# A change to a kernel

A Trainium2 kernel in Tile. Each change is traced through the code before it is run; then its result is given, and at the end why.

## The inputs

From the reference program:

~~~python
kernel_name = 'mk_adj_resnorm_d1_adj_512_9267eb'
def setup_inputs(seed: int = 0):
    np.random.seed(seed)
    _w = jnp.asarray
    def _rec_inputs():
        import jax
        import jax.numpy as jnp
        _gk = jax.random.key(seed)
        x = -0.0002928 + 1 * jax.random.normal(jax.random.fold_in(_gk, 1), (16, 1024, 512), jnp.float32)
        _w = (1.0 + jnp.arange(1024, dtype=jnp.float32)) ** -0.5
        _w = _w / _w.mean()
        _pij = jnp.clip(0.00390625 * _w[:, None] * _w[None, :], 0.0, 1.0)
        _a = jax.random.uniform(jax.random.fold_in(_gk, 2), (1024, 1024)) < _pij
        _af = _a.astype(jnp.float32)
        adj = _af
        return x, adj
    x, adj = _rec_inputs()
    def _L0_gnn_setup():
        import jax, jax.numpy as jnp
        import numpy as np
        B, N, D, H = (4, 2048, 512, 8)
        HD = D // H
        key = jax.random.key(seed)
        ks = jax.random.split(key, 10)
        x = jax.random.normal(ks[0], (B, N, D), dtype=jnp.float32)
        adj = (jax.random.uniform(ks[1], (N, N)) < 0.1).astype(jnp.float32)
        s = 1.0 / np.sqrt(D)
        Wq = jax.random.normal(ks[2], (D, D), dtype=jnp.float32) * s
        Wk = jax.random.normal(ks[3], (D, D), dtype=jnp.float32) * s
        Wv = jax.random.normal(ks[4], (D, D), dtype=jnp.float32) * s
        Wo = jax.random.normal(ks[5], (D, D), dtype=jnp.float32) * s
        bq = jnp.zeros((D,), jnp.float32)
        bk = jnp.zeros((D,), jnp.float32)
        bv = jnp.zeros((D,), jnp.float32)
        bo = jnp.zeros((D,), jnp.float32)
        return {'x': x, 'adj': adj, 'Wq': Wq, 'bq': bq, 'Wk': Wk, 'bk': bk, 'Wv': Wv, 'bv': bv, 'Wo': Wo, 'bo': bo}
    _L0_gnn_all = _L0_gnn_setup()
    _L0_gnn_in = {k: v for k, v in _L0_gnn_all.items() if k in ('Wq', 'bq', 'Wk', 'bk', 'Wv', 'bv', 'Wo', 'bo', )}
    del _L0_gnn_all
    return {
        "x": x,
        "adj": adj,
        "L0_gnn_Wq": _L0_gnn_in["Wq"],
        "L0_gnn_bq": _L0_gnn_in["bq"],
        "L0_gnn_Wk": _L0_gnn_in["Wk"],
        "L0_gnn_bk": _L0_gnn_in["bk"],
        "L0_gnn_Wv": _L0_gnn_in["Wv"],
        "L0_gnn_bv": _L0_gnn_in["bv"],
        "L0_gnn_Wo": _L0_gnn_in["Wo"],
        "L0_gnn_bo": _L0_gnn_in["bo"],
    }
~~~

## The kernel

This version passes the check below. Parts that the changes do not touch are left out, as marked.

~~~python
from contextlib import ExitStack
import concourse.bass as bass
# ... lines 3 to 8 stand in the diff
BF16 = mybir.dt.bfloat16
I32 = mybir.dt.int32
AF = mybir.ActivationFunctionType
OP = mybir.AluOpType
AX = mybir.AxisListType
# ... lines 14 to 25 stand in the diff
AHEAD_LAST = 11
# ... lines 27 to 33 stand in the diff
LEAD_SHARE = 3.45
LAST_SHARE = 3.0
P = 128
def tile_general(tc, ident, W, wk, wv, bias_qk, bo_bc, x, adj, out):
    nc = tc.nc
    B, N, D = x.shape
    HD = D // HEADS
    NPAIR = D // P
    NT = N // P
    HALF = N // 2
    scale = 1.0 / HD ** 0.5
    with tc.tile_pool(name="gwork", bufs=1) as work, tc.tile_pool(name="gsmall", bufs=2) as small, \
            tc.tile_pool(name="gpsum", bufs=1, space=bass.MemoryType.PSUM) as psum:
        W = dict(W)
        for name, w in (("k", wk), ("v", wv)):
            W[name] = work.tile([P, NPAIR, D], F32, name=f"g_w{name}")
# ... lines 50 to 52 left out
        with tc.For_i(0, B, 1) as b:
            xs = work.tile([P, NT, D], F32, name="g_x")
            nc.sync.dma_start(xs, x[ds(b, 1), :, :].rearrange("o (t p) d -> p (o t) d", p=P))
            xT = work.tile([P, NPAIR, N], F32, name="g_xT")
            for c in range(NPAIR):
                p = psum.tile([P, 2, HALF], F32, tag="g_big", name=f"g_pxT_{c}", bufs=3)
                for t in range(NT):
                    nc.tensor.transpose(p[:, t // 4, ts(t % 4, P)], xs[:, t, ts(c, P)], ident)
                nc.vector.tensor_copy(xT[:, c, :], p.rearrange("p a n -> p (a n)"))
            v = work.tile([P, NT, D], F32, name="g_v")
            for t in range(NT):
                p = psum.tile([P, 2, HALF], F32, tag="g_big", name=f"g_pv_{t}", bufs=3)
                for c in range(NPAIR):
                    nc.tensor.matmul(p[:, 0, :], xT[:, c, ts(t, P)], W["v"][:, c, :], start=(c == 0), stop=(c == NPAIR - 1))
                nc.scalar.copy(v[:, t, :], p[:, 0, :])
            oT = work.tile([P, NPAIR, N], F32, name="g_oT")
            for hp in range(NPAIR):
# ... lines 70 to 86 left out
                for qt in range(NT):
# ... lines 88 to 91 left out
                    for h in range(2):
# ... lines 93 to 99 left out
                        nc.vector.tensor_tensor_reduce(
                            out=e, in0=sc.rearrange("p a n -> p (a n)"), in1=m,
                            scale=-1.0, scalar=3.0e38, op0=OP.add, op1=OP.min, accum_out=st[:, 0:1],
# ... lines 103 to 148 left out
):
    nc = tc.nc
    B, N, D = x.shape
    HD = D // HEADS
    NPAIR = D // P
    NT = N // P
    HALF = N // 2
    HD2 = D // 2
    scale = 1.0 / HD ** 0.5
# ... lines 158 to 162 left out
    const = ctx.enter_context(tc.tile_pool(name="const", bufs=1))
    ident = const.tile([P, P], F32, name="ident")
    make_identity(nc, ident)
    W = {}
    for name in "qo":
        W[name] = const.tile([P, NPAIR, D], F32, name=f"w{name}")
    bias_qk = const.tile([P, 2 * NPAIR], F32, name="bias_qk")
    bo_bc = const.tile([P, D], F32, name="bo_bc")
    flag = const.tile([1, 1], I32, name="flag")
    def broadcast(t, v):
        nc.scalar.dma_start(t, bass.AP(tensor=v.tensor, offset=v.offset, ap=[[0, P], [1, D]]))
    def load_w(t, w):
        nc.scalar.dma_start(t, w.rearrange("(c p) e -> p c e", p=P))
    with ExitStack() as main:
        one = main.enter_context(tc.tile_pool(name="one", bufs=1))
        work = main.enter_context(tc.tile_pool(name="work", bufs=1))
        small = main.enter_context(tc.tile_pool(name="small", bufs=4))
        psum = main.enter_context(tc.tile_pool(name="psum", bufs=1, space=bass.MemoryType.PSUM))
        dram = main.enter_context(tc.tile_pool(name="dram", bufs=1, space=bass.MemoryType.DRAM))
        def fill_psum(name):
            return psum.tile([P, HALF], F32, tag="fill", name=name, bufs=4)
        neg_half = one.tile([P, 1], F32, name="neg_half")
        nc.gpsimd.memset(neg_half, -0.5)
        neg_one = one.tile([P, 1], F32, name="neg_one")
        nc.gpsimd.memset(neg_one, -1.0)
        mean = one.tile([P, 1], F32, name="mean")
        nc.gpsimd.memset(mean, 1.0 / N)
        place = one.tile([P, N], F32, name="place")
        nc.gpsimd.iota(place, pattern=[[1, N]], base=1, channel_multiplier=0, allow_small_or_imprecise_dtypes=True)
        placed = one.tile([P, max(BLOCKS)], F32, name="placed")
        nc.gpsimd.iota(placed, pattern=[[P, max(BLOCKS)]], base=1, channel_multiplier=1, allow_small_or_imprecise_dtypes=True)
        query = one.tile([P, NT], F32, name="query")
        nc.gpsimd.iota(query, pattern=[[P, NT]], base=0, channel_multiplier=1, allow_small_or_imprecise_dtypes=True)
        before = one.tile([P, P], F32, name="before")
# ... lines 197 to 203 stand in the diff
        key_row = one.tile([P, NB], I32, name="key_row")
# ... lines 205 to 213 stand in the diff
        bias_rows = one.tile([2 * NPAIR, P], F32, name="bias_rows")
        bv_rows = one.tile([NPAIR, P], F32, name="bv_rows")
        def loads():
            load_w(W["q"], wq)
            broadcast(bq_bc, bq)
            nc.vector.tensor_scalar(bq_bc, bq_bc, scale, None, op0=OP.mult)
            yield
            B12[0] = work.tile([P, 2, D], F32, tag="kv", name="b12", bufs=5)
            load_w(B11, wk[0:HD2, :])
            load_w(B21, wk[HD2:D, :])
            load_w(B12[0], wv[0:HD2, :])
            load_w(B22, wv[HD2:D, :])
            for _ in range(3):
                yield
            load_w(W["o"], wo)
            for i in range(ROWS):
                nc.scalar.dma_start(kv_rows[i][N:N + 1, 0:D], zero)
            nc.vector.tensor_scalar(before, place[:, 0:P], -1.0, query[:, 0:1], op0=OP.add, op1=OP.is_gt)
            yield
            nc.vector.tensor_tensor(T1, B12[0], B11, op=OP.subtract)
            yield
            nc.vector.tensor_tensor(T2, B22, T1, op=OP.subtract)
            yield
            nc.vector.tensor_tensor(T3, B22, B12[0], op=OP.subtract)
            nc.vector.tensor_tensor(T4, B21, T2, op=OP.subtract)
            yield
            broadcast(bo_bc, bo)
            nc.scalar.dma_start(bias_rows[0:NPAIR, :], bq.rearrange("(c p) -> c p", p=P))
# ... lines 242 to 254 stand in the diff
            nc.tensor.transpose(pb[:, 2 * NPAIR:3 * NPAIR], bv_rows, ident[:NPAIR, :NPAIR])
            yield
# ... lines 257 to 263 stand in the diff
            for c in range(NPAIR):
                nc.tensor.matmul(pb, bvb[:, c, :], W["o"][:, c, :], start=(c == 0), stop=(c == NPAIR - 1))
            yield
            nc.vector.tensor_tensor(bo_bc, pb, bo_bc, op=OP.add)
        now, plan, rest, urgent = [0], {}, {}, []
        def later(k, fn):
# ... lines 270 to 279 stand in the diff
            nc.gpsimd.tensor_tensor(v, a, place[:, 0:N], op=OP.mult)
            st = small.tile([P, 4], F32, name="est")
# ... lines 282 to 291 stand in the diff
                if r < J // 8 - 1:
                    nc.vector.scalar_tensor_tensor(
                        v, v, kl[:, r * 8 + 7:r * 8 + 8], v, op0=OP.is_lt, op1=OP.mult
                    )
                    yield
            nc.vector.tensor_scalar(off, kl[:, 0:1], 0.0, N + 1.0, op0=OP.is_le, op1=OP.mult)
            nc.vector.tensor_tensor(kl[:, 0:1], kl[:, 0:1], off, op=OP.add)
            rows, missing = kr[:, 0:K], absent[:, own[t]:own[t] + K]
            nc.vector.tensor_scalar(rows, kl[:, 0:K], -1.0, float(N), op0=OP.add, op1=OP.min)
            nc.vector.tensor_scalar(missing, rows, 0.0, None, op0=OP.is_lt)
            yield
            nc.vector.scalar_tensor_tensor(
# ... lines 304 to 317 stand in the diff
                check[:, NT + t:NT + t + 1], deg, float(K - J), lim, op0=OP.add, op1=OP.max
            )
            of = work.tile([P, max(BLOCKS) * P], F32, tag="of", name=f"of_{t}", bufs=1)
            o, span = of[:, 0:nb * P], place[:, 0:nb * P]
            nc.vector.tensor_scalar(o, span, off, None, op0=OP.is_gt)
            nc.vector.scalar_tensor_tensor(o, span, end, o, op0=OP.is_le, op1=OP.mult)
            yield
            step = min(nb, HALF // (J + 2))
            assert step * J <= D
            for i0 in range(0, nb, step):
                n = min(step, nb - i0)
                g0 = first[t] + i0
                pg = fill_psum(f"pe_{t}_{i0}")
                g = pg[:, 0:n * (J + 2)].rearrange("p (n j) -> p n j", n=n)
                for i in range(n):
                    nc.tensor.matmul(g[:, i, :], of[:, ts(i0 + i, P)], kl, start=True, stop=True)
                yield
                e = small.tile([P, 2, n], F32, tag=f"ee{n}", name=f"ee_{t}_{i0}", bufs=2)
                m = work.tile([P, D], F32, tag="qk", name=f"em_{t}_{i0}", bufs=2)[:, 0:n * J].rearrange("p (n j) -> p n j", n=n)
                nc.vector.tensor_tensor(e[:, 0, :], placed[:, i0:i0 + n], g[:, :, J], op=OP.subtract)
                nc.vector.tensor_tensor(
                    m, place[:, None, 0:J].to_broadcast([P, n, J]), e[:, 0, :, None].to_broadcast([P, n, J]),
                    op=OP.is_equal,
                )
                nc.vector.tensor_tensor(m, g[:, :, 0:J], m, op=OP.mult)
                nc.vector.tensor_reduce(e[:, 1, :], m, axis=AX.X, op=OP.add)
                nc.vector.tensor_scalar(e[:, 1, :], e[:, 1, :], -1.0, None, op0=OP.add)
                nc.vector.tensor_scalar(e[:, 0, :], e[:, 1, :], 0.0, NO_ROW, op0=OP.is_lt, op1=OP.mult)
                nc.vector.tensor_tensor(key_row[:, g0:g0 + n], e[:, 1, :], e[:, 0, :], op=OP.max)
                nc.vector.tensor_copy(query_row[:, g0:g0 + n], g[:, :, J + 1])
            for i0 in range(0, nb, 4):
                n = min(4, nb - i0)
                pt = fill_psum(f"pof_{t}_{i0}")
                for i in range(n):
                    nc.tensor.transpose(pt[:, ts(i, P)], of[:, ts(i0 + i, P)], ident)
                yield
# ... lines 354 to 359 stand in the diff
            if b < B:
                X[b, t] = work.tile([P, D], F32, tag="x", name=f"x_{b}_{t}", bufs=3)
                nc.sync.dma_start(X[b, t], x[b, ds(t * P, P), :])
        def transpose_x(b, t):
            def pe():
                xs = X.pop((b, t))
                p = fill_psum(f"pxT_{b}_{t}")
                for c in range(NPAIR):
                    nc.tensor.transpose(p[:, ts(c, P)], xs[:, ts(c, P)], ident)
                def out():
                    XT[b, t] = work.tile([P, D], F32, tag="xT", name=f"xT_{b}_{t}", bufs=4)
                    nc.scalar.copy(XT[b, t], p)
                    n = b * NT + t + 3
                    load_x(n // NT, n % NT)
                    if t % 2 and (b, t) != (0, 1):
                        later(1, combine)
                def combine():
                    s = [work.tile([P, HD2], F32, tag=f"s{i}", name=f"s{i}_{b}_{t}", bufs=1 + i // 4) for i in (1, 2, 3, 4)]
                    x0, x1 = XT[b, t - 1], XT[b, t]
                    nc.vector.tensor_tensor(s[0], x1[:, 0:HD2], x1[:, HD2:D], op=OP.add)
                    nc.vector.tensor_tensor(s[2], x0[:, 0:HD2], x1[:, 0:HD2], op=OP.subtract)
                    nc.vector.tensor_tensor(s[1], s[0], x0[:, 0:HD2], op=OP.subtract)
                    nc.vector.tensor_tensor(s[3], x0[:, HD2:D], s[1], op=OP.subtract)
                    SX[b, t // 2] = s
                later(1, out)
            return [(TRANSPOSE, pe, None)]
        def product(name, lhs, w, out):
            def unit(c):
                if c == 0:
                    PS[name] = fill_psum(name)
                p = PS[name]
                nc.tensor.matmul(p, lhs()[:, ts(c, P)], w[:, c, :], start=(c == 0), stop=(c == NPAIR - 1))
                if c == NPAIR - 1:
                    del PS[name]
                    later(1, lambda: out(p))
# ... lines 395 to 404 stand in the diff
            def new_kv(i):
                KV[b, tt[i]] = work.tile([P, 2 * D], F32, tag="kv", name=f"kv_{b}_{tt[i]}", bufs=5)
                return KV[b, tt[i]]
            def out_q(i, p):
                assert gathered[0] >= NB * (b - ROWS + 1)
                q = work.tile([P, D], F32, tag="q", name=f"q_{b}_{tt[i]}", bufs=2)
                nc.vector.scalar_tensor_tensor(q, p, scale, bq_bc, op0=OP.mult, op1=OP.add)
                later(1, lambda: nc.sync.dma_start(q_rows[b % ROWS][ds(tt[i] * P, P), :], q))
                later_last(1, lambda: norm(b, tt[i], 0, q))
            def out_k(i, p):
                kv = new_kv(i)
                nc.scalar.copy(kv[:, 0:D], p)
                later_last(1, lambda: norm(b, tt[i], 1, kv[:, 0:D]))
            def out_v(i, p):
                nc.scalar.copy(KV[b, tt[i]][:, D:], p)
                send(i)
            def send(i):
                kv = KV[b, tt[i]]
                later(1, lambda: nc.sync.dma_start(kv_rows[b % ROWS][ds(tt[i] * P, P), :], kv))
                R["sent"] = R.get("sent", 0) + 1
                if R["sent"] == 2:
                    later(1, add_v)
                    if j == NT // 2 - 1:
                        later(2, lambda: urgent.append(mean_pe))
            def add_v():
                kv = [KV.pop((b, t))[:, D:] for t in tt]
                if j == 0:
                    VSUM[b] = work.tile([P, D], F32, tag="vsum", name=f"vsum_{b}", bufs=1)
                    nc.vector.tensor_tensor(VSUM[b], kv[0], kv[1], op=OP.add)
                else:
                    for v in kv:
                        nc.vector.tensor_tensor(VSUM[b], VSUM[b], v, op=OP.add)
            def mean_pe():
                p = fill_psum(f"pm_{b}")
                nc.tensor.matmul(p[0:1, :], mean, VSUM.pop(b), start=True, stop=True)
                def out():
# ... lines 441 to 444 left out
                    nrm = NRM.pop(b)
# ... lines 446 to 488 left out
            def temp(name):
                R[name] = work.tile([P, D], F32, tag=name, name=f"{name}_{b}_{j}", bufs=1)
                return R[name]
            def out_e():
                nc.scalar.copy(temp("e"), R["x"])
            def out_w():
                nc.vector.tensor_tensor(temp("w"), R["p6"], R["e"], op=OP.add)
            def out_g():
                nc.vector.tensor_tensor(temp("g"), R["p7"], R["w"], op=OP.add)
            def out_k1():
                kv = KV[b, tt[1]]
                nc.vector.tensor_tensor(kv[:, 0:D], R["p4"], R["g"], op=OP.add)
                send(1)
                later_last(1, lambda: norm(b, tt[1], 1, kv[:, 0:D]))
            def out_v1():
                nc.vector.tensor_tensor(new_kv(1)[:, D:], R["z"], R["g"], op=OP.add)
                R["v1"] = True
            def out_v0():
                nc.vector.tensor_tensor(KV[b, tt[0]][:, D:], R["z"], R["w"], op=OP.add)
# ... lines 508 to 510 left out
            units = []
            units += unit("x", lambda: a(0, 0), B11, True, out_e, None)
            units += unit("p6", s(2), T2, True, out_w, None)
            units += q0
            units += unit("x", lambda: a(0, 1), B21, False, lambda: out_k(0, R["x"]), "e")
            units += unit("p7", s(3), T3, True, out_g, None)
            units += xt
            units += unit("z", s(1), T1, True, out_v1, None)
            units += q1
            units += unit("p4", lambda: a(1, 1), T4, True, out_k1, None)
# ... lines 521 to 537 stand in the diff
                OT.pop((b, t))
                y = Y[b, t]
                st = small.tile([P, 5], F32, name="stats", bufs=6)
                if (b, t) not in biased:
                    nc.vector.tensor_tensor(y, p, y, op=OP.add)
                nc.vector.scalar_tensor_tensor(
                    y, p if (b, t) in biased else bo_bc, 1.0, y, op0=OP.mult, op1=OP.add, accum_out=st[:, 0:1]
                )
                def centre():
                    nc.vector.tensor_scalar(st[:, 1:2], st[:, 0:1], -1.0 / D, None, op0=OP.mult)
                def spread():
                    sq = work.tile([P, D], F32, tag="ysq", name=f"ysq_{b}_{t}", bufs=1)
                    nc.scalar.activation(sq, y, AF.Square, bias=st[:, 1:2], accum_out=st[:, 2:3])
                def variance():
                    nc.vector.tensor_scalar(st[:, 2:3], st[:, 2:3], 1.0 / D, EPS, op0=OP.mult, op1=OP.add)
                    nc.gpsimd.tensor_tensor(st[:, 3:4], st[:, 2:3], neg_half, op=OP.pow)
                def shift():
# ... lines 555 to 579 stand in the diff
                g = first[t] + i - OWN[t]
                tag, bufs = ("qg", QG_BUFS) if fronts or i % 2 else ("xT", 4)
                QG[n] = work.tile([P, D], F32, tag=tag, name=f"qg_{n}", bufs=bufs)
                nc.gpsimd.indirect_dma_start(
                    out=QG[n], out_offset=None, in_=q_rows[b % ROWS],
                    in_offset=bass.IndirectOffsetOnAxis(ap=query_row[:, g:g + 1], axis=0),
                )
            tag, bufs = ("kvg", KG_BUFS) if fronts or n % 5 % 2 == 0 else ("kv", 5)
            KG[n] = work.tile([P, 2 * D], F32, tag=tag, name=f"kvg_{n}", bufs=bufs)
            nc.gpsimd.indirect_dma_start(
                out=KG[n], out_offset=None, in_=kv_rows[b % ROWS],
                in_offset=bass.IndirectOffsetOnAxis(ap=key_row[:, g:g + 1], axis=0),
                bounds_check=N, oob_is_err=False,
# ... lines 593 to 595 left out
        def products(n):
            b, t, i = blocks[n]
            if i < OWN[t]:
                q = QT[b, t] if i < OWN[t] - 1 else QT.pop((b, t))
            else:
                q = QG.pop(n)
            QK[n] = work.tile([P, D], F32, tag="qk", name=f"qk_{n}", bufs=2)
            nc.vector.tensor_tensor(QK[n], q, KG[n][:, 0:D], op=OP.mult)
        def scores(n):
            S[n] = small.tile([P, HEADS], F32, tag="s", name=f"s_{n}", bufs=4)
            nc.vector.tensor_reduce(S[n], QK.pop(n).rearrange("p (h d) -> p h d", d=HD), axis=AX.X, op=OP.add)
        def exponentials(n):
            b, t, i = blocks[n]
            if i == 0:
                PV[n] = work.tile([P, D + HEADS], F32, tag="pv0", name=f"pv_{n}", bufs=2)
            else:
                PV[n] = work.tile([P, D + HEADS], F32, tag="pv", name=f"pv_{n}", bufs=PV_BUFS)
            bias = absent[:, own[t] + i:own[t] + i + 1] if i < OWN[t] else 0.0
# ... lines 614 to 620 stand in the diff
                for h in range(HEADS):
                    nc.scalar.activation(
                        pv[:, ts(h, HD)], v[:, ds(D + h * HD, HD)], AF.Copy, scale=pv[:, D + h:D + h + 1]
                    )
                return
            nc.vector.tensor_tensor(
                pv[:, 0:D].rearrange("p (h d) -> p h d", d=HD),
                v[:, D:].rearrange("p (h d) -> p h d", d=HD),
                pv[:, D:, None].to_broadcast([P, HEADS, HD]), op=OP.mult,
            )
        def add_own(n):
            b, t, i = blocks[n]
            pv = PV.pop(n)
            if i == 0:
                PV[b, t] = pv
            else:
                nc.vector.tensor_tensor(PV[b, t], PV[b, t], pv, op=OP.add)
        def add_up(n):
            b, t, i = blocks[n]
            i -= OWN[t]
            if i == 0:
                PSUM[b, t] = psum.tile([P, 2, HALF], F32, tag="sum", name=f"sum_{b}_{t}", bufs=1)
            m, pv = sums[:, first[t] + i, :], PV.pop(n)
            kw = dict(start=(i == 0), stop=(i == BLOCKS[t] - 1))
# ... lines 645 to 661 stand in the diff
                    nc.tensor.transpose(p[:, ts(c, P)], o[:, ts(c, P)], ident)
                def out():
                    OT[b, t] = work.tile([P, D], F32, tag="oT", name=f"oT_{b}_{t}", bufs=LAZY + 2)
                    nc.scalar.copy(OT[b, t], p)
                    if b * NT + t in SPILL:
                        later(1, lambda: nc.sync.dma_start(spill[b * NT + t - SPILL[0]], OT.pop((b, t))))
                        spilled.append((b, t))
                    else:
                        later(1, lambda: done.append((b, t)))
                later(1, out)
            later(1, lambda: urgent.append(transpose))
            if not fronts:
                coming.append((b, t))
        def guard():
            g = small.tile([P, 4], F32, name="g")
            for i in range(2):
                nc.vector.tensor_reduce(g[:, i:i + 1], gmax[:, ts(i, B)], axis=AX.X, op=OP.max)
            nc.vector.tensor_reduce(g[:, 2:3], check, axis=AX.X, op=OP.max)
            nc.vector.tensor_copy(g[:, 3:4], bk_norm)
            yield
            pg = fill_psum("pgt")
            nc.tensor.transpose(pg[0:4, 0:P], g, ident)
            yield
            m = small.tile([4, 1], F32, name="gm")
            nc.vector.tensor_reduce(m, pg[0:4, 0:P], axis=AX.X, op=OP.max)
            yield
            pg = fill_psum("pgt2")
            nc.tensor.transpose(pg[0:1, 0:4], m, ident[0:4, 0:4])
            yield
            r = small.tile([1, 8], F32, name="r")
            nc.vector.tensor_copy(r[:, 0:4], pg[0:1, 0:4])
            yield
            yield
            half = neg_half[0:1, 0:1]
            for i in (0, 1, 3):
                nc.gpsimd.tensor_scalar(r[:, i:i + 1], r[:, i:i + 1], 1e-30, None, op0=OP.max)
                nc.gpsimd.tensor_tensor(r[:, 4 + i:5 + i], r[:, i:i + 1], half, op=OP.pow)
                nc.gpsimd.tensor_tensor(r[:, i:i + 1], r[:, i:i + 1], r[:, 4 + i:5 + i], op=OP.mult)
            yield
            yield
            yield
            nc.vector.tensor_tensor(r[:, 4:5], r[:, 1:2], r[:, 3:4], op=OP.add)
            nc.vector.tensor_tensor(r[:, 4:5], r[:, 4:5], r[:, 0:1], op=OP.mult)
            nc.vector.tensor_scalar(r[:, 4:5], r[:, 4:5], LIMIT, None, op0=OP.is_le)
# ... lines 706 to 721 stand in the diff
            for b in range(B):
                for j in range(NT // 2):
                    fronts += pair(b, j)
            fronts_time = sum(u[0] for u in fronts)
            batch_time = fronts_time / B
            finishing, last_finish, reloads, last_reload = [], -LEAD_IN, 0, 0
            fronts_end = (B - 1) * NB - EARLY - 3
            credit = 0.0
            for t in range(3):
                load_x(0, t)
            n = -LEAD_IN
            while n < total or plan or rest or urgent or done or finishing or spilled:
# ... lines 734 to 736 left out
                elif n >= SPILL[0] // NT * NB + NB:
                    share = sum(u[0] for u in fronts) / max(fronts_end - n, 1) + NS * SUM / NB if fronts else LAST_SHARE
                elif n % NB == 0:
                    left = sum(u[0] for u in fronts)
                    goal = fronts_time - (n // NB + 2 + EARLY / NB) * batch_time
                    share = (max(0.0, left - goal) + NT * NPAIR * PRODUCT + NS * SUM) / NB
# ... lines 743 to 746 left out
                while gathered[0] < min(n + (AHEAD if fronts else AHEAD_LAST) + 1, total) and blocks[gathered[0]][0] in set_up:
# ... lines 748 to 751 left out
                if 0 <= n < total and blocks[n][2] < OWN[blocks[n][1]]:
# ... lines 753 to 757 left out
                for fn in plan.pop(n, ()):
                    fn()
                if 0 <= n + 2 < total and by_act(n + 2):
                    weigh(n + 2)
                for fn in rest.pop(n, ()):
                    fn()
                credit += share
                if 0 <= n < total and blocks[n][2] >= OWN[blocks[n][1]]:
                    add_up(n)
                    credit -= SUM
                for tile_done in done[:0 if fronts and len(done) < LAZY else 1 if fronts else 2] + coming:
# ... lines 769 to 775 stand in the diff
                while credit > 0 or urgent:
                    if urgent and not (first_unit and fronts):
                        urgent.pop(0)()
                        continue
                    if not finishing and len(done) > (LAZY if fronts else 0) and n > loaded.get(done[0], n) and n > last_finish + 1:
                        finishing = finish(*done.pop(0))
                        last_finish = n
                    units = finishing or fronts
                    if not units:
                        if urgent:
                            urgent.pop(0)()
# ... lines 787 to 789 left out
                    if ready and not ready():
                        if urgent:
                            urgent.pop(0)()
# ... lines 793 to 799 left out
                preps += prep.pop(n, [])
                preps = [g for g in preps if next(g, True) is None]
# ... lines 802 to 805 left out
    with tc.If(word > 0):
        tile_general(tc, ident, W, wk, wv, bias_qk, bo_bc, x, adj, out)
_INS = ['x', 'adj', 'L0_gnn_Wq', 'L0_gnn_bq', 'L0_gnn_Wk', 'L0_gnn_bk', 'L0_gnn_Wv', 'L0_gnn_bv', 'L0_gnn_Wo', 'L0_gnn_bo']
_OUTS = [((16, 1024, 512), 'float32')]
def kernel(**inputs):
# ... lines 811 to 817 left out
    for name in _INS:
        a = _np.ascontiguousarray(inputs[name])
        arrays[f"in_{name}_dram"] = a
        args.append(nc.dram_tensor(f"in_{name}_dram", a.shape, _mybir.dt.from_np(a.dtype), kind="ExternalInput").ap())
    for i, (shape, dtype) in enumerate(_OUTS):
        dt = _mybir.dt.from_np(_np.dtype(dtype))
        args.append(nc.dram_tensor(f"out_{i}_dram", shape, dt, kind="ExternalOutput").ap())
# ... lines 825 to 829 left out
~~~

## The check

Each version is built for the chip and then run in the instruction-level simulator with its race detector on. The run must end, and the outputs must be finite and agree with the reference within bounds. A version can fail by a data race, a semaphore race, a deadlock, NaN or inf, wrong values, a read of memory that it has not written, or a refusal by the build. The simulator fills memory that was never written with NaN and refuses most reads of bytes that still belong to an earlier tile. Tile gives a tile its slot at its first write; tiles of one tag take their slots in the order in which the code first writes them, while other ready work may be reordered; a deadlock over slots is found when the kernel is built.

## Change 1, to the kernel above

~~~diff
--- before.py
+++ after.py
@@ -3,6 +3,7 @@
 import concourse.tile as tile
 from concourse import mybir
 from concourse.bass import ds, ts
+from concourse.bass_types import dram_disjoint_views
 from concourse.masks import make_identity
 from concourse._compat import with_exitstack
 F32 = mybir.dt.float32
@@ -14,12 +15,12 @@
 HEADS = 8
 EPS = 1e-5
 NEG = 1e9
-LIMIT = 28.0
-OWN = (7, 3, 3, 1, 1, 2, 2, 2)
-BLOCKS = (5, 2, 1, 2, 2, 1, 1, 1)
-DEGREE = (80, 16, 16, 16, 16, 16, 16, 16)
+LIMIT = 31.0
+OWN = (1, 2, 2, 3, 4, 5, 5, 7)
+BLOCKS = (0, 0, 0, 0, 0, 0, 1, 5)
+DEGREE = (8, 8, 8, 8, 8, 8, 16, 80)
 AHEAD = 8
-KG_BUFS, QG_BUFS, QT_BUFS, PV_BUFS = 8, 4, 3, 5
+KG_BUFS, QG_BUFS, QT_BUFS, PV_BUFS, Y_BUFS = 8, 4, 4, 5, 5
 NO_ROW = 65536.0
 LAZY = 2
 SPILL = range(102, 112)
@@ -27,7 +28,7 @@
 ROWS = 3
 EARLY = 11
 LEAD_IN = 34
-EDGES_FROM = (-33, -30, -18, -14, -10, -5, 0, 5)
+EDGES_FROM = (-14, -13, -12, -10, -8, -4, -6, -9)
 PRODUCT = 0.86
 SUM = 0.87
 TRANSPOSE = 0.44
@@ -197,7 +198,7 @@
         bq_bc = one.tile([P, D], F32, name="bq_bc")
         bk_norm = one.tile([P, 1], F32, name="bk_norm")
         B11, B21, B22, T1, T2, T3, T4 = (
-            one.tile([P, 2, D], F32, name=name) for name in ("b11", "b21", "b22", "t1", "t2", "t3", "t4")
+            work.tile([P, 2, D], F32, tag=name, name=name, bufs=1) for name in ("b11", "b21", "b22", "t1", "t2", "t3", "t4")
         )
         B12 = [None]
         sums = one.tile([P, NS, P], F32, name="sums")
@@ -205,9 +206,17 @@
         query_row = one.tile([P, NS], I32, name="query_row")
         absent = one.tile([P, NB - NS], F32, name="absent")
         check = one.tile([P, 2 * NT], F32, name="check")
+        asked, ranked = (one.tile([P, NT, 2], F32, name=name) for name in ("asked", "ranked"))
+        key, rank = (one.tile([P, NT], F32, name=name) for name in ("key", "rank"))
+        rank_row, asked_row = (one.tile([P, NT], I32, name=name) for name in ("rank_row", "asked_row"))
+        ADJ = []
         gmax = one.tile([P, 2 * B], F32, name="gmax")
         kv_rows = [dram.tile([N + 1, 2 * D], F32, name=f"kv_rows_{i}") for i in range(ROWS)]
         q_rows = [dram.tile([N, D], F32, name=f"q_rows_{i}") for i in range(ROWS)]
+        order = dram.tile([N, 2], F32, name="order")
+        order_views = dram_disjoint_views(order, NT)
+        out_views = dram_disjoint_views(out, B * NT)
+        x_rows = x.rearrange("b n d -> (b n) d")
         spill = [dram.tile([P, D], F32, name=f"spill_{i}") for i in range(len(SPILL))]
         zero = work.tile([1, D], F32, tag="q", name="zero", bufs=2)
         nc.gpsimd.memset(zero, 0.0)
@@ -242,13 +251,13 @@
             nc.scalar.dma_start(bias_rows[NPAIR:, :], bk.rearrange("(c p) -> c p", p=P))
             nc.scalar.dma_start(bv_rows, bv.rearrange("(c p) -> c p", p=P))
         def bias_setup():
-            bk_bc = work.tile([P, D], F32, tag="y", name="bk_bc", bufs=4)
+            bk_bc = work.tile([P, D], F32, tag="y", name="bk_bc", bufs=Y_BUFS)
             broadcast(bk_bc, bk)
             yield
-            n8 = small.tile([P, HEADS], F32, name="bk_norms")
+            n4 = small.tile([P, NPAIR], F32, name="bk_norms")
             nc.vector.tensor_tensor(bk_bc, bk_bc, bk_bc, op=OP.mult)
-            nc.vector.tensor_reduce(n8, bk_bc.rearrange("p (h d) -> p h d", d=HD), axis=AX.X, op=OP.add)
-            nc.vector.tensor_reduce(bk_norm, n8, axis=AX.X, op=OP.max)
+            nc.vector.tensor_reduce(n4, bk_bc.rearrange("p (h d) -> p h d", d=P), axis=AX.X, op=OP.add)
+            nc.vector.tensor_reduce(bk_norm, n4, axis=AX.X, op=OP.max)
             yield
             pb = fill_psum("pb")
             nc.tensor.transpose(pb[:, 0:2 * NPAIR], bias_rows, ident[:2 * NPAIR, :2 * NPAIR])
@@ -257,7 +266,7 @@
             nc.vector.tensor_copy(bias_qk, pb[:, 0:2 * NPAIR])
             bv_col = one.tile([P, NPAIR], F32, name="bv_col")
             nc.vector.tensor_copy(bv_col, pb[:, 2 * NPAIR:3 * NPAIR])
-            bvb = work.tile([P, NPAIR, P], F32, tag="y", name="bvb", bufs=4)
+            bvb = work.tile([P, NPAIR, P], F32, tag="y", name="bvb", bufs=Y_BUFS)
             nc.vector.tensor_copy(bvb, bv_col[:, :, None].to_broadcast([P, NPAIR, P]))
             yield
             pb = fill_psum("pb3")
@@ -270,10 +279,66 @@
             plan.setdefault(now[0] + k, []).append(fn)
         def later_last(k, fn):
             rest.setdefault(now[0] + k, []).append(fn)
+        def ranks():
+            for _ in range(2):
+                yield
+            for t in range(NT):
+                ADJ.append(work.tile([P, N], F32, tag="kvg", name=f"adj_{t}", bufs=KG_BUFS))
+                nc.gpsimd.dma_start(ADJ[t], adj[ds(t * P, P), :])
+            zeros = small.tile([P, 2 * NT], F32, name="order_first", bufs=1)
+            nc.gpsimd.memset(zeros, 0.0)
+            nc.gpsimd.dma_start(order.rearrange("(p t) c -> p (t c)", p=P), zeros)
+            nc.vector.tensor_copy(asked[:, :, 0], query)
+            for _ in range(4):
+                yield
+            for t in range(NT):
+                nc.scalar.activation(ADJ[t], ADJ[t], AF.Copy, accum_out=asked[:, t, 1:2])
+                if t % 2:
+                    yield
+            nc.vector.scalar_tensor_tensor(key, asked[:, :, 1], float(N), query, op0=OP.mult, op1=OP.add)
+            keys = work.tile([P, N], F32, tag="kv", name="keys", bufs=5)
+            nc.vector.tensor_copy(keys.rearrange("p (t q) -> p t q", t=NT), key[:, :, None].to_broadcast([P, NT, P]))
+            yield
+            pk = [fill_psum(f"pkeys_{i}") for i in range(2)]
+            for t in range(NT):
+                nc.tensor.matmul(pk[t // 4][:, ts(t % 4, P)], keys[:, ts(t, P)], ident, start=True, stop=True)
+            yield
+            row = work.tile([P, N], F32, tag="kv", name="key_of", bufs=5)
+            for i in range(2):
+                nc.scalar.copy(row[:, ts(i, HALF)], pk[i])
+            yield
+            for t in range(NT):
+                nc.vector.scalar_tensor_tensor(
+                    keys, row, key[:, t:t + 1], place, op0=OP.is_lt, op1=OP.min, accum_out=rank[:, t:t + 1]
+                )
+                if t % 3 == 2:
+                    yield
+            nc.vector.tensor_copy(rank_row, rank)
+            yield
+            for t in range(NT):
+                nc.gpsimd.indirect_dma_start(
+                    out=order_views[t], out_offset=bass.IndirectOffsetOnAxis(ap=rank_row[:, t:t + 1], axis=0),
+                    in_=asked[:, t, :], in_offset=None,
+                )
+            for _ in range(2):
+                yield
+            nc.sync.dma_start(ranked, order.rearrange("(t p) c -> p t c", p=P))
+            yield
+            nc.vector.tensor_copy(asked_row, ranked[:, :, 0])
+        def checks():
+            for t in range(NT):
+                a = ADJ[t]
+                nc.scalar.activation(a, a, AF.Square, bias=neg_one, scale=2.0)
+                nc.scalar.activation(a, a, AF.Square, bias=neg_one, accum_out=check[:, t:t + 1])
+                yield
+                nc.gpsimd.memset(a, 0.0)
+        listed = set()
         def edges(t):
             nb, J, K = BLOCKS[t], DEGREE[t], OWN[t]
             a = work.tile([P, N], F32, tag="kv", name=f"a_{t}", bufs=5)
-            nc.sync.dma_start(a, adj[ds(t * P, P), :])
+            nc.gpsimd.indirect_dma_start(
+                out=a, out_offset=None, in_=adj, in_offset=bass.IndirectOffsetOnAxis(ap=asked_row[:, t:t + 1], axis=0)
+            )
             for _ in range(3):
                 yield
             v = work.tile([P, N], F32, tag="kv", name=f"codes_{t}", bufs=5)
@@ -282,10 +347,6 @@
             deg, end, lim, off = (st[:, i:i + 1] for i in range(4))
             kl = small.tile([P, J + 2], F32, tag=f"kl{J}", name=f"kl_{t}", bufs=2)
             kr = small.tile([P, max(OWN)], F32, tag="kr", name=f"kr_{t}", bufs=2)
-            yield
-            nc.scalar.activation(a, a, AF.Copy, accum_out=deg)
-            nc.scalar.activation(a, a, AF.Square, bias=neg_one, scale=2.0)
-            nc.scalar.activation(a, a, AF.Square, bias=neg_one, accum_out=check[:, t:t + 1])
             yield
             for r in range(J // 8):
                 nc.vector.max(out=kl[:, ts(r, 8)], in_=v)
@@ -304,14 +365,18 @@
                 key_row[:, NS + own[t]:NS + own[t] + K], missing, NO_ROW, rows, op0=OP.mult, op1=OP.max
             )
             nc.vector.tensor_scalar(missing, missing, -NEG, None, op0=OP.mult)
-            nc.vector.tensor_scalar(deg, deg, -float(K), 0.0, op0=OP.add, op1=OP.max)
+            nc.vector.tensor_scalar(deg, ranked[:, t, 1:2], -float(K), 0.0, op0=OP.add, op1=OP.max)
+            if not nb:
+                nc.vector.tensor_copy(check[:, NT + t:NT + t + 1], deg)
+                listed.add(t)
+                return
             yield
             po = fill_psum(f"poff_{t}")
             nc.tensor.matmul(po[:, 0:1], before, deg, start=True, stop=True)
             yield
             nc.vector.tensor_copy(off, po[:, 0:1])
             nc.vector.tensor_scalar(kl[:, J:J + 1], po[:, 0:1], -float(K), None, op0=OP.add)
-            nc.vector.tensor_copy(kl[:, J + 1:J + 2], query[:, t:t + 1])
+            nc.vector.tensor_copy(kl[:, J + 1:J + 2], ranked[:, t, 0:1])
             nc.vector.tensor_tensor(end, off, deg, op=OP.add)
             nc.vector.tensor_scalar(lim, end, -float(nb * P), 0.0, op0=OP.add, op1=OP.max)
             nc.vector.scalar_tensor_tensor(
@@ -354,6 +419,7 @@
                 nc.scalar.copy(
                     sums[:, first[t] + i0:first[t] + i0 + n, :], pt[:, 0:n * P].rearrange("p (n q) -> p n q", n=n)
                 )
+            listed.add(t)
         X, XT, SX, KV, VSUM, NRM, Y, OT, PS = {}, {}, {}, {}, {}, {}, {}, {}, {}
         set_up = {}
         def load_x(b, t):
@@ -395,10 +461,10 @@
             return [(PRODUCT, lambda c=c: unit(c), None) for c in range(NPAIR)]
         def norm(b, t, i, s):
             if t == 0 and i == 0:
-                NRM[b] = work.tile([P, 2, NT, HEADS], F32, tag="nrm", name=f"nrm_{b}", bufs=2)
-            for h in range(HEADS):
-                sq = work.tile([P, HD], F32, tag="sq", name=f"sq_{b}_{t}_{i}_{h}", bufs=2)
-                nc.scalar.activation(sq, s[:, ts(h, HD)], AF.Square, accum_out=NRM[b][:, i, t, h:h + 1])
+                NRM[b] = work.tile([P, 2, NT, NPAIR], F32, tag="nrm", name=f"nrm_{b}", bufs=2)
+            for h in range(NPAIR):
+                sq = work.tile([P, P], F32, tag="sq", name=f"sq_{b}_{t}_{i}_{h}", bufs=2)
+                nc.scalar.activation(sq, s[:, ts(h, P)], AF.Square, accum_out=NRM[b][:, i, t, h:h + 1])
         def pair(b, j):
             tt = 2 * j, 2 * j + 1
             R = {}
@@ -521,17 +587,23 @@
             units += unit("z", s(4), B22, False, out_v0, "v1")
             return units
         loaded, biased = {}, {}
-        def load_y(b, t, tag="y", bufs=4):
-            Y[b, t] = work.tile([P, D], F32, tag=tag, name=f"y_{b}_{t}", bufs=bufs)
+        def load_y(b, t, k=None):
+            if k is None:
+                Y[b, t] = work.tile([P, D], F32, tag="y", name=f"y_{b}_{t}", bufs=Y_BUFS)
+            else:
+                Y[b, t] = work.tile([P, 2, D], F32, tag=f"t{k % 4 + 1}", name=f"y_{b}_{t}", bufs=1)[:, 0, :]
             loaded[b, t] = now[0]
-            nc.sync.dma_start(Y[b, t], x[b, ds(t * P, P), :])
+            nc.gpsimd.indirect_dma_start(
+                out=Y[b, t], out_offset=None, in_=x_rows,
+                in_offset=bass.IndirectOffsetOnAxis(ap=asked_row[:, t:t + 1], axis=0), element_offset=b * N * D,
+            )
             if fronts or t % 2:
                 later(2 if fronts else 3, lambda: nc.gpsimd.tensor_tensor(Y[b, t], Y[b, t], bo_bc, op=OP.add))
                 biased[b, t] = True
         def reload(b, t, k):
             OT[b, t] = work.tile([P, D], F32, tag="ewg"[k % 3], name=f"oTs_{b}_{t}", bufs=1)
             nc.sync.dma_start(OT[b, t], spill[b * NT + t - SPILL[0]])
-            load_y(b, t, "q", 2)
+            load_y(b, t, k)
             later(2, lambda: done.append((b, t)))
         def finish(b, t):
             def out(p):
@@ -555,25 +627,31 @@
                     nc.vector.tensor_tensor(st[:, 4:5], st[:, 3:4], st[:, 1:2], op=OP.mult)
                 def norm_out():
                     nc.scalar.activation(y, y, AF.Identity, bias=st[:, 4:5], scale=st[:, 3:4])
-                    later(1, store)
+                    later(2, store)
                 def store():
-                    nc.sync.dma_start(out_ap[b, ds(t * P, P), :], y)
+                    nc.gpsimd.indirect_dma_start(
+                        out=out_rows[b, t], out_offset=bass.IndirectOffsetOnAxis(ap=asked_row[:, t:t + 1], axis=0),
+                        in_=y, in_offset=None, element_offset=b * N * D,
+                    )
                     del Y[b, t]
                 later(1, centre)
                 later_last(1, spread)
                 later(2, variance)
                 later(3, shift)
                 later_last(4, norm_out)
-            out_ap = out_dram
             return product(f"po_{b}_{t}", lambda: OT[b, t], W["o"], out)
         KG, QG, PV, PSUM, QT = {}, {}, {}, {}, {}
         blocks = [(b, t, i) for b in range(B) for t in range(NT) for i in range(OWN[t] + BLOCKS[t])]
         def gather(n):
             b, t, i = blocks[n]
+            assert t in listed
             if i == 0:
                 tag, bufs = ("qt", QT_BUFS) if fronts or t % 2 else ("x", 3)
                 QT[b, t] = work.tile([P, D], F32, tag=tag, name=f"qt_{b}_{t}", bufs=bufs)
-                nc.sync.dma_start(QT[b, t], q_rows[b % ROWS][ds(t * P, P), :])
+                nc.gpsimd.indirect_dma_start(
+                    out=QT[b, t], out_offset=None, in_=q_rows[b % ROWS],
+                    in_offset=bass.IndirectOffsetOnAxis(ap=asked_row[:, t:t + 1], axis=0),
+                )
             if i < OWN[t]:
                 g = NS + own[t] + i
             else:
@@ -614,7 +692,7 @@
             nc.scalar.activation(PV[n][:, D:], S.pop(n), AF.Exp, bias=bias)
         def by_act(n):
             b, t, i = blocks[n]
-            return 0 < i < OWN[t] or ((b in (0, B - 1) or i >= OWN[t]) and n % 2 == 0)
+            return 0 < i < OWN[t] or n % 2 == 0
         def weigh(n):
             v, pv = KG.pop(n), PV[n]
             if by_act(n):
@@ -645,17 +723,24 @@
             nc.tensor.matmul(PSUM[b, t][:, 0, 0:HD2], m, pv[:, 0:HD2], **kw)
             nc.tensor.matmul(PSUM[b, t][:, 1, 0:HD2 + HEADS], m, pv[:, HD2:], **kw)
         def normalise(b, t):
-            s, pv = PSUM.pop((b, t)), PV.pop((b, t))
+            pv = PV.pop((b, t))
             o = work.tile([P, D], F32, tag="o", name=f"o_{b}_{t}", bufs=2)
             r = small.tile([P, HEADS], F32, tag="rden", name=f"rden_{b}_{t}", bufs=2)
-            nc.vector.tensor_tensor(r, s[:, 1, HD2:HD2 + HEADS], pv[:, D:], op=OP.add)
+            if BLOCKS[t]:
+                s = PSUM.pop((b, t))
+                nc.vector.tensor_tensor(r, s[:, 1, HD2:HD2 + HEADS], pv[:, D:], op=OP.add)
+                nc.vector.tensor_tensor(
+                    o.rearrange("p (a d) -> p a d", a=2), s[:, :, 0:HD2], pv[:, 0:D].rearrange("p (a d) -> p a d", a=2),
+                    op=OP.add,
+                )
+                nc.vector.reciprocal(r, r)
+                pv = o
+            else:
+                nc.vector.reciprocal(r, pv[:, D:])
             nc.vector.tensor_tensor(
-                o.rearrange("p (a d) -> p a d", a=2), s[:, :, 0:HD2], pv[:, 0:D].rearrange("p (a d) -> p a d", a=2),
-                op=OP.add,
+                o.rearrange("p (h d) -> p h d", d=HD), pv[:, 0:D].rearrange("p (h d) -> p h d", d=HD),
+                r[:, :, None].to_broadcast([P, HEADS, HD]), op=OP.mult,
             )
-            nc.vector.reciprocal(r, r)
-            o8 = o.rearrange("p (h d) -> p h d", d=HD)
-            nc.vector.tensor_tensor(o8, o8, r[:, :, None].to_broadcast([P, HEADS, HD]), op=OP.mult)
             def transpose():
                 p = fill_psum(f"poT_{b}_{t}")
                 for c in range(NPAIR):
@@ -706,16 +791,15 @@
             nc.vector.tensor_scalar(r[:, 5:6], r[:, 2:3], 0.0, None, op0=OP.is_le)
             nc.vector.tensor_tensor(r[:, 6:7], r[:, 4:5], r[:, 5:6], op=OP.mult)
             nc.vector.tensor_scalar(flag, r[:, 6:7], -1.0, 1.0, op0=OP.mult, op1=OP.add)
-        out_dram = out
+        out_rows = {(b, t): out_views[b * NT + t].rearrange("b n d -> (b n) d") for b in range(B) for t in range(NT)}
         done, coming, spilled, gathered, fronts = [], [], [], [0], []
-        for i in range(KG_BUFS):
-            nc.gpsimd.memset(work.tile([P, 2 * D], F32, tag="kvg", name=f"kvg_first_{i}", bufs=KG_BUFS), 0.0)
         total = len(blocks)
         prep = {}
         for t in range(NT):
             prep.setdefault(EDGES_FROM[t], []).append(edges(t))
         prep.setdefault(12 - LEAD_IN, []).append(bias_setup())
-        preps = [loads()]
+        prep.setdefault(-24, []).append(checks())
+        preps = [loads(), ranks()]
         prep.setdefault((B - 1) * NB - 4, []).append(guard())
         with tc.manual_schedule():
             fronts += transpose_x(0, 0) + transpose_x(0, 1)
@@ -769,7 +853,7 @@
                     if tile_done not in loaded and sum(b * NT + t not in SPILL for b, t in Y) < 4:
                         load_y(*tile_done)
                 coming[:] = [t for t in coming if t not in loaded]
-                if spilled and not fronts and n > last_reload + 2 and sum(b * NT + t in SPILL for b, t in Y) < 2:
+                if spilled and not fronts and n > last_reload + 2 and sum(b * NT + t in SPILL for b, t in Y) < 3:
                     reload(*spilled.pop(0), reloads)
                     reloads, last_reload = reloads + 1, n
                 first_unit = True
~~~

### Trace

1. Hunks in order.
- Import of `dram_disjoint_views`.
- `OWN`, `BLOCKS`, `DEGREE` retuned for queries sorted by degree; `LIMIT` 31.0; `QT_BUFS` 4, `Y_BUFS` 5; new `EDGES_FROM`.
- `B11`…`T4` move to `work`, one tag each, `bufs=1`.
- New `asked`, `ranked`, `key`, `rank`, `rank_row`, `asked_row`; DRAM `order`; views of `order` and `out`; `x_rows`.
- `bias_setup` and `norm`: norms per pair of heads.
- New `ranks()` (tags kvg, kv, fill) and `checks()`.
- `edges`: rows gathered by `asked_row`, degree from `ranked`, early return when `nb` is 0.
- `load_y`, `gather`, `store`: indirect DMAs; reloaded `Y` takes tags t1..t4.
- `by_act`, `normalise` branch, kvg memsets removed, spill limit 3.

2. Constants. `sum(OWN)` = 29, NS = 6, NB = 35. The old values were 21, 15, 36. `placed` is still sized by `max(BLOCKS)` = 5. The lines defining `first`, `own`, NS and NB are left out. Space per partition: `sums` shrinks by 9·512 = 4608 B, qt and y each grow 2048 B, `sq` grows 512 B, `nrm` shrinks 512 B. `order_first` adds 64 B and six small tiles add about 256 B. The net is near zero and the total cannot be formed.

3. Timing. The first advance of `preps` is taken as n = −34, so a generator runs segment k at n = −35+k.
- `ranks`: segment 3 (n=−32) loads ADJ, and segments 7–10 (−28..−25) run the eight Copy activations.
- Segment 11 (−24) writes `key` and `keys`, 12 the matmuls, 13 (−22) `row`.
- Segments 14–16 (−21..−19) write `rank` and `rank_row`, 17 (−18) scatters.
- Segment 19 (−16) loads `ranked`, 20 (−15) writes `asked_row`.

The earliest edge is `EDGES_FROM[0]` = −14, so its read of `asked_row` follows the write by one step. `checks` starts at −24, after the last Copy at −25.

4. Rank values. `key` = deg·1024 + query, distinct for every query and far below 2^24. The matmul gives out[m,n] = Σk keys[k,m]·ident[k,n] = key[n,t], so `row[p, t·128+n]` holds the key of query t·128+n on every partition. Four `start=True` matmuls share a bank in disjoint columns. The Trainium skill, "PSUM — Partial Sum Buffer", states that the first-matmul flag clears bits and not data, so the earlier columns stay intact. `is_lt` gives 0 or 1, and `min` with `place` ≥ 1 keeps it. The accumulator is taken as a sum, as the `op1=OP.add` use in `finish` needs; the Trainium skill does not say which operation a `min` form accumulates with. As a sum, `rank` is a permutation of 0..1023. `keys` is overwritten only after the matmuls read it, which Tile tracks on the tile.

5. Slots of tag kv, `bufs=5`. `B12[0]` is read last by pair units. `keys` and `row` live from −24 to −19, and `a_t` and `codes_t` start at −14. `a` lives from start to start+3, and `v` from start+3 for about J/8+1 steps. For starts −14, −13, −12, −10, −9, −8 that is three to four edge tiles at a time, beside the kv tiles of the fronts, whose pacing is in left-out lines. A shortage cannot be derived from the printed code.

6. Do kvg slots hold written bytes when a gather skips a row (`bounds_check=N, oob_is_err=False`)? The eight ADJ tiles are [128,1024] fp32, 4096 B, the same size as `[P, 2*D]`. They fill all eight slots, and `nc.gpsimd.memset(a, 0.0)` clears each by n=−16. This stands in for the removed memsets: eight tiles of the tag, finite bytes, released before the first KG. `check[:, 0:8]` comes from `checks`, and `check[:, 8:16]` from both branches of `edges`.

7. `order`. Three kinds of access touch it:
- `nc.gpsimd.dma_start(order.rearrange(...), zeros)` at −32, under the name `order`;
- eight scatters to `order_views[t]` at −18;
- `nc.sync.dma_start(ranked, order.rearrange(...))` at −16, under the name `order`.

The `out_views[...]` objects rearrange as "b n d", so each view spans the whole tensor and only declares the views disjoint from one another. Does the load wait for the scatters? The Trainium skill, "DMA: Bandwidth & Descriptors", states that a DMA reading what another wrote must wait on its completion semaphore, and that nothing else orders them. The two bare yields order the trace only, and the load is issued from another queue. No printed line adds a dependency. The edge exists only if Tile counts a view's write as an access of its parent tile. The Trainium skill does not say. The same question holds between the zero fill and the scatters: `rank_row` does not depend on the fill, so no data chain closes it. The printed lines show writes under one name and the read under another.

8. `out_views`. The 128 stores write rows b·1024 + `asked_row[:, t]`, distinct given a permutation. `tile_general` writes `out` under the parent name inside `tc.If`, which is scheduled as a discrete unit after the main body. Offsets reach 15·1024·512 elements plus row 1023, inside the tensor.

9. `assert t in listed`. With an 8-step lookahead at n=0, tile t's first block (0, 1, 3, 5, 8, 12, 17, 23) is gathered from n = index − 8 at the earliest, and only once batch 0 is set up. `edges(0)` passes three yields, then about four more, and lists near −7. Tile 7 has ten rounds of max from −9, ending near +12, against a gather at 15. Tile 6 starts at −6 and is needed at 9. The margins are thin but consistent.

10. Reload slots. `k % 4 + 1` cycles t1..t4 with at most three spilled `Y` alive. `not fronts` guarantees that T1..T4 have no later reader. `if k is None` sends k=0 to t1 properly. In `normalise`, tiles with `BLOCKS[t]` = 0 skip `PSUM.pop`, and `add_up` never runs for them. A query with no edges has its first key redirected to row N. If a degree exceeds `OWN`, `check` is positive and the general path writes the result.

11. `norm`. Squares over 128 columns bound two heads at once, so the guard is conservative, and a miss leads only to `tile_general`. The `nrm` reduction is in left-out lines 441–488.

12. Weighing. Values, indices and slots close in steps 3–6 and 8–11, with kv pressure and space left open. The riskiest new access is the load of `ranked` from `order` in step 7. It reads under the parent name bytes that were scattered under view names, from another queue, with no printed wait. The zero fill means such a read would find written memory, so the fault would appear as an unordered DRAM write and read. If the views are tied to the parent, the version should pass. The forecast is a data race on `order`, by a modest margin.

Verdict before the run: it fails with a data race (chance of passing: 42 in 100).

### Result

The version deadlocked.

~~~text
DeadlockException: Deadlock detected!
Tile codes_0_724 (needed by I-725, InstTensorTensor from kernel.py::345) is waiting for a slot of tag 'kv' of pool 'work' (bufs=5); all of that tag's slots are held by a_0_647, a_1_668, a_2_705, kv_0_6_653, kv_0_7_717.
If the tiles on a line above must be live at the same time, raise bufs= for their tag or give some of them another tag.
  line 909, in kernel: with _tile.TileContext(nc) as tc:
~~~

## Trying a fix

The message says that `codes_0` waits for a slot of tag `kv` while `a_0`, `a_1`, `a_2`, `kv_0_6` and `kv_0_7` hold all five. The new `EDGES_FROM` opens -14, -13, -12 start three generators on successive steps, and each keeps `a` until its own codes are formed three steps later. So at -11 the write of `codes_0`, which would free `a_0`, needs a fourth edge slot beside the pair of `kv` tiles, whose `send` and `add_v` are likely still to come. By the printed starts, four edge tiles meet again at -7, -5 and -3. The change moved the check activations to `checks`, so the product is the only reader of `a`. Forming the codes in place frees one slot for every tile and keeps the new starts; more `bufs` would cost 4096 bytes a partition each.

~~~diff
--- before.py
+++ after.py
@@ -342,5 +342,5 @@
             for _ in range(3):
                 yield
-            v = work.tile([P, N], F32, tag="kv", name=f"codes_{t}", bufs=5)
+            v = a
             nc.gpsimd.tensor_tensor(v, a, place[:, 0:N], op=OP.mult)
             st = small.tile([P, 4], F32, name="est")
~~~

One tile per edge generator now lives from its start to its last `max`: four steps for `J` 8, five for 16, thirteen for 80. With the printed starts at most three are alive, since an older generator frees its tile before a new one starts in the same step. Two pair tiles make exactly five. A third `kv` tile could deadlock again, and the tags `qt` or `y`, or the accesses to `order`, may hide another fault. Passing is more likely than not. Chance of passing: 69 in 100.

The patched version deadlocked.

~~~text
DeadlockException: Deadlock detected!
Tile pv_71_3783 (needed by I-3784, InstActivation from kernel.py::692) is waiting for a slot of tag 'pv0' of pool 'work' (bufs=2); all of that tag's slots are held by pv_58_3290, pv_70_3761.
Tile kvg_78_3857 (needed by I-3860, InstDMACopy from kernel.py::667) is waiting for a slot of tag 'kvg' of pool 'work' (bufs=8); all of that tag's slots are held by kvg_70_3630, kvg_71_3638, kvg_72_3642, kvg_73_3697, kvg_74_3733, kvg_75_3769, kvg_76_3787, kvg_77_3823.
If the tiles on a line above must be live at the same time, raise bufs= for their tag or give some of them another tag.
  line 909, in kernel: with _tile.TileContext(nc) as tc:
~~~

### A second try, on top of the first

The first fault is gone and one that it hid now shows. `pv_71` waits for `pv0`, whose two slots `pv_58` and `pv_70` hold. With 35 blocks a batch, 58 opens tile 7 of batch 1, whose sums end at 69; 70 is tile 0 of batch 2, and 71 opens tile 1. The new `OWN` makes tile 0 one block long, so three first blocks overlap where the old 7, 3, 3 kept them apart. `normalise`, which frees `pv_58`, likely stands in the Vector queue behind work that needs `pv_71`, or ScalarE work behind its `Exp`. `kvg_78` follows: all eight slots are held from `kvg_70` on. First blocks of tiles with at most two own blocks live about as long as a `pv` tile, so they can share that tag without more space.

~~~diff
--- before.py
+++ after.py
@@ -685,5 +685,5 @@
         def exponentials(n):
             b, t, i = blocks[n]
-            if i == 0:
+            if i == 0 and OWN[t] > 2:
                 PV[n] = work.tile([P, D + HEADS], F32, tag="pv0", name=f"pv_{n}", bufs=2)
             else:
~~~

Blocks 70, 71 and 73 leave `pv0`, so `pv_58` no longer meets them there, and later first blocks overlap in pairs. If exponentials run about three blocks ahead, as the message suggests, `pv` holds four tiles and at most five, its `PV_BUFS`, near 70 to 74. The left-out loop lines set that lead, so the count is likely and not proved. No space is added. A later slot shortage, in `qt` or after the fronts, remains the main risk. Chance of passing: 62 in 100.

The patched version passed the check.

The pass confirms that both shortages are gone, without a run on a chip. It does not prove which queue edge closed the second cycle, or the three-block lead: both guessed at left-out lines. The retag was never run alone. The patch cures the fault for the check and keeps the change. It gives up the separate codes tile and lets short tiles' first blocks compete for `pv`. By the printed starts, `kv` has no slack beside two pair tiles.

## Why change 1 failed

A tile whose freeing instruction must first obtain a slot of the same tag holds one slot while it waits for another. Before the change the starts stood at least three steps apart, so raw rows did not pile up.

A tag for first blocks needs a slot for each tile between its exponentials and `normalise`. The old tiles were at least three blocks long; the new ones begin 1, 2, 2.

On a chip. The build stops while the instructions are being ordered, so no program exists and nothing reaches a chip.

The trace in hindsight. Step 5 reached the place and left it: "A shortage cannot be derived from the printed code." It let each `a` leave after three steps regardless, though the releasing instruction itself needs a second `kv` slot. Its own upper count of four edge tiles, beside the two that the printed `pair` holds until `add_v`, makes six for five slots; whether they meet at such a step rests on left-out lines. Step 5 also had `B12[0]` read last by pair units. The printed units name `B11`, `B21`, `B22` and `T1` to `T4`; the last printed reader of `B12[0]` is the subtraction into `T3` in `loads`.

Step 2 recounted the block totals from the new `OWN`, but the trace did not count `pv0` at a batch boundary, where a tile is now one block long.

Step 7 left open whether "writes under one name and the read under another" meant no ordering, and step 12 ranked a race from it above the slots. The patched version keeps those lines and raised no race. A build deadlock would also come before any race. Step 9's −7 for `edges(0)` recounts to −9: after the first three yields come two more, not four. Step 10's "If a degree exceeds `OWN`, `check` is positive" holds only for tiles with no blocks. For tiles 6 and 7 `check` turns positive only when a degree exceeds `DEGREE[t]` or the rest of the edges exceeds `nb * P`.

To carry over. When a change packs the start steps of staged generators closer together, or shortens the tiles that a pipeline works through, count the slots of each shared tag at the worst step. Look first at a tile whose last reader writes a new tile of the same tag, since it holds one slot while it waits for another.
